# Expert-weight scale reduction moved from the self-attention loop to the transition between the two attention phases, and from PSUM bank 7 to bank 4

A Trainium2 kernel in raw Bass, reviewed for correctness before it was run.

## The reference

~~~python
import numpy as np
import jax
import jax.numpy as jnp
def _softmax(x, axis=-1):
    return jax.nn.softmax(x, axis=axis)
def _gelu(x):
    return jax.nn.gelu(x, approximate=True)
def _silu(x):
    return jax.nn.silu(x)
def _sigmoid(x):
    return jax.nn.sigmoid(x)
def _layernorm(x, axis=-1, eps=1e-05):
    m = jnp.mean(x, axis=axis, keepdims=True)
    v = jnp.var(x, axis=axis, keepdims=True)
    return (x - m) / jnp.sqrt(v + eps)
def _scatter_add(tgt, idx, src, axis=0):
    return tgt.at[idx].add(src)
def _segment_sum(src, seg, n):
    return jax.ops.segment_sum(src, seg, n)
kernel_name = 'mk_decoder_postln_d1_seqx_r8_6ca796'
def setup_inputs(seed: int=0):
    np.random.seed(seed)
    _w = jnp.asarray
    def _rec_inputs():
        import jax
        import jax.numpy as jnp
        _rk = jax.random.key(seed)
        x = 0.0003765 + 1 * jax.random.normal(jax.random.fold_in(_rk, 1), (32, 128, 128), jnp.float32)
        _lenS = 128 - jax.random.randint(jax.random.fold_in(_rk, 7), (32,), 0, max(1, 128 // 4) + 1, jnp.int32)
        _lenS2 = 128 - jax.random.randint(jax.random.fold_in(_rk, 8), (32,), 0, max(1, 128 // 4) + 1, jnp.int32)
        _ctx_1024P = jax.random.normal(jax.random.fold_in(_rk, 11), (32, 16, 128), jnp.float32)
        _ctx_1024c = jax.random.dirichlet(jax.random.fold_in(_rk, 511), 0.3 * jnp.ones((16,), jnp.float32), (32, 128))
        _ctx_1024t = jnp.einsum('bsk,bkd->bsd', _ctx_1024c, _ctx_1024P)
        _ctx_1024t = _ctx_1024t * jax.lax.rsqrt(jnp.mean(jnp.square(_ctx_1024t)) + 1e-12) * 0.953939
        ctx_1024 = -0.000292821 + 1.00034 * (_ctx_1024t + 0.3 * jax.random.normal(jax.random.fold_in(_rk, 611), (32, 128, 128), jnp.float32))
        _validS = jnp.arange(128)[None, :] < _lenS[:, None]
        _validS2 = jnp.arange(128)[None, :] < _lenS2[:, None]
        _causal = jnp.tril(jnp.ones((128, 128), dtype=bool))
        mask_BxS2_bf0 = jnp.logical_not(jnp.ones((32, 128), dtype=bool))
        return (x, ctx_1024, mask_BxS2_bf0)
    x, ctx_1024, mask_BxS2_bf0 = _rec_inputs()
    def _L0_attn_setup():
        import jax, jax.numpy as jnp
        import numpy as np
        EPS = 1e-05
        N_HEADS = 16
        def _rmsnorm(x):
            return x * jax.lax.rsqrt(jnp.mean(x * x, axis=-1, keepdims=True) + 1e-06)
        def _act_quant(x):
            s = 127.0 / jnp.clip(jnp.max(jnp.abs(x), axis=-1, keepdims=True), EPS)
            xq = jnp.clip(jnp.round(x * s), -128, 127) / s
            return x + jax.lax.stop_gradient(xq - x)
        def _weight_quant(w):
            s = 1.0 / jnp.clip(jnp.mean(jnp.abs(w)), EPS)
            wq = jnp.clip(jnp.round(w * s), -1, 1) / s
            return w + jax.lax.stop_gradient(wq - w)
        def bitlinear(x, w):
            xq = _act_quant(_rmsnorm(x))
            wq = _weight_quant(w)
            return jnp.einsum('bsd,ed->bse', xq, wq)
        key = jax.random.key(seed)
        kx, kq, kk, kv, ko = jax.random.split(key, 5)
        B, S, D = (2, 512, 128)
        return {'x': jax.random.normal(kx, (B, S, D), dtype=jnp.float32), 'wq': jax.random.normal(kq, (D, D), dtype=jnp.float32) * 0.02, 'wk': jax.random.normal(kk, (D, D), dtype=jnp.float32) * 0.02, 'wv': jax.random.normal(kv, (D, D), dtype=jnp.float32) * 0.02, 'wo': jax.random.normal(ko, (D, D), dtype=jnp.float32) * 0.02}
    _L0_attn_all = _L0_attn_setup()
    _L0_attn_in = {k: v for k, v in _L0_attn_all.items() if k in ('wq', 'wk', 'wv', 'wo')}
    del _L0_attn_all
    def _L0_xattn_setup():
        import jax, jax.numpy as jnp
        import numpy as np
        NUM_HEADS = 16
        key = jax.random.key(seed)
        ks = jax.random.split(key, 8)
        B, S, D = (2, 256, 128)
        scale = 1.0 / np.sqrt(D)
        return {'v': jax.random.normal(ks[0], (B, S, D), jnp.float32), 'k': jax.random.normal(ks[1], (B, S, D), jnp.float32), 'q': jax.random.normal(ks[2], (B, S, D), jnp.float32), 'mask': jnp.zeros((B, S), dtype=bool), 'Wq': jax.random.normal(ks[3], (D, D), jnp.float32) * scale, 'bq': jnp.zeros((D,), jnp.float32), 'Wk': jax.random.normal(ks[4], (D, D), jnp.float32) * scale, 'bk': jnp.zeros((D,), jnp.float32), 'Wv': jax.random.normal(ks[5], (D, D), jnp.float32) * scale, 'bv': jnp.zeros((D,), jnp.float32)}
    _L0_xattn_all = _L0_xattn_setup()
    _L0_xattn_in = {k: v for k, v in _L0_xattn_all.items() if k in ('Wq', 'bq', 'Wk', 'bk', 'Wv', 'bv')}
    del _L0_xattn_all
    def _L0_ffn_setup():
        import jax, jax.numpy as jnp
        import numpy as np
        B, S, D, F, E = (2, 256, 128, 512, 8)
        LN_EPS = 1e-05
        def _layer_norm(x, gamma, beta):
            mu = jnp.mean(x, axis=-1, keepdims=True)
            var = jnp.mean(jnp.square(x - mu), axis=-1, keepdims=True)
            return (x - mu) * jax.lax.rsqrt(var + LN_EPS) * gamma + beta
        key = jax.random.key(seed)
        ks = jax.random.split(key, 8)
        def xavier(k, shape):
            fan_in, fan_out = (shape[-1], shape[-2])
            a = jnp.sqrt(6.0 / (fan_in + fan_out))
            return jax.random.uniform(k, shape, jnp.float32, -a, a)
        return {'tgt': jax.random.normal(ks[0], (B, S, D), jnp.float32), 'Wr': xavier(ks[1], (E, D)), 'br': jnp.zeros((E,), jnp.float32), 'W1': xavier(ks[2], (E, F, D)), 'b1': jnp.zeros((E, F), jnp.float32), 'W2': xavier(ks[3], (E, D, F)), 'b2': jnp.zeros((E, D), jnp.float32), 'gamma': jnp.ones((D,), jnp.float32), 'beta': jnp.zeros((D,), jnp.float32)}
    _L0_ffn_all = _L0_ffn_setup()
    _L0_ffn_in = {k: v for k, v in _L0_ffn_all.items() if k in ('Wr', 'br', 'W1', 'b1', 'W2', 'b2', 'gamma', 'beta')}
    del _L0_ffn_all
    return {'x': x, 'ctx_1024': ctx_1024, 'mask_BxS2_bf0': mask_BxS2_bf0, 'L0_attn_wq': _L0_attn_in['wq'], 'L0_attn_wk': _L0_attn_in['wk'], 'L0_attn_wv': _L0_attn_in['wv'], 'L0_attn_wo': _L0_attn_in['wo'], 'L0_xattn_Wq': _L0_xattn_in['Wq'], 'L0_xattn_bq': _L0_xattn_in['bq'], 'L0_xattn_Wk': _L0_xattn_in['Wk'], 'L0_xattn_bk': _L0_xattn_in['bk'], 'L0_xattn_Wv': _L0_xattn_in['Wv'], 'L0_xattn_bv': _L0_xattn_in['bv'], 'L0_ffn_Wr': _L0_ffn_in['Wr'], 'L0_ffn_br': _L0_ffn_in['br'], 'L0_ffn_W1': _L0_ffn_in['W1'], 'L0_ffn_b1': _L0_ffn_in['b1'], 'L0_ffn_W2': _L0_ffn_in['W2'], 'L0_ffn_b2': _L0_ffn_in['b2'], 'L0_ffn_gamma': _L0_ffn_in['gamma'], 'L0_ffn_beta': _L0_ffn_in['beta']}
def reference(x, ctx_1024, mask_BxS2_bf0, L0_attn_wq, L0_attn_wk, L0_attn_wv, L0_attn_wo, L0_xattn_Wq, L0_xattn_bq, L0_xattn_Wk, L0_xattn_bk, L0_xattn_Wv, L0_xattn_bv, L0_ffn_Wr, L0_ffn_br, L0_ffn_W1, L0_ffn_b1, L0_ffn_W2, L0_ffn_b2, L0_ffn_gamma, L0_ffn_beta):
    import jax
    import jax.numpy as jnp
    def _L0_attn_ref(x, wq, wk, wv, wo):
        import jax, jax.numpy as jnp
        import numpy as np
        EPS = 1e-05
        N_HEADS = 16
        def _rmsnorm(x):
            return x * jax.lax.rsqrt(jnp.mean(x * x, axis=-1, keepdims=True) + 1e-06)
        def _act_quant(x):
            s = 127.0 / jnp.clip(jnp.max(jnp.abs(x), axis=-1, keepdims=True), EPS)
            xq = jnp.clip(jnp.round(x * s), -128, 127) / s
            return x + jax.lax.stop_gradient(xq - x)
        def _weight_quant(w):
            s = 1.0 / jnp.clip(jnp.mean(jnp.abs(w)), EPS)
            wq = jnp.clip(jnp.round(w * s), -1, 1) / s
            return w + jax.lax.stop_gradient(wq - w)
        def bitlinear(x, w):
            xq = _act_quant(_rmsnorm(x))
            wq = _weight_quant(w)
            return jnp.einsum('bsd,ed->bse', xq, wq)
        B, S, D = x.shape
        H = N_HEADS
        Dh = D // H
        q = bitlinear(x, wq).reshape(B, S, H, Dh)
        k = bitlinear(x, wk).reshape(B, S, H, Dh)
        v = bitlinear(x, wv).reshape(B, S, H, Dh)
        scores = jnp.einsum('bshd,bstd->bsht', q, k) / Dh ** 0.5
        attn = jax.nn.softmax(scores, axis=-1)
        ctx = jnp.einsum('bsht,bstd->bshd', attn, v)
        ctx = jnp.swapaxes(ctx, 1, 2).reshape(B, S, D)
        return bitlinear(ctx, wo)
    def _L0_xattn_ref(v, k, q, mask, Wq, bq, Wk, bk, Wv, bv):
        import jax, jax.numpy as jnp
        import numpy as np
        NUM_HEADS = 16
        B, Sq, D = q.shape
        H = NUM_HEADS
        hd = D // H
        def proj(x, W, b):
            y = jnp.einsum('bsd,ed->bse', x, W) + b
            return y.reshape(B, -1, H, hd).transpose(0, 2, 1, 3)
        qh = proj(q, Wq, bq)
        kh = proj(k, Wk, bk)
        vh = proj(v, Wv, bv)
        scores = jnp.einsum('bhqd,bhkd->bhqk', qh, kh) / jnp.sqrt(jnp.asarray(hd, jnp.float32))
        m = mask[:, None, None, :]
        scores = jnp.where(m, -jnp.inf, scores)
        w = jax.nn.softmax(scores, axis=-1)
        w = jnp.where(m, 0.0, w)
        out = jnp.einsum('bhqk,bhkd->bhqd', w, vh)
        return out.transpose(0, 2, 1, 3).reshape(B, Sq, D)
    def _L0_ffn_ref(tgt, Wr, br, W1, b1, W2, b2, gamma, beta):
        import jax, jax.numpy as jnp
        import numpy as np
        B, S, D, F, E = (2, 256, 128, 512, 8)
        LN_EPS = 1e-05
        def _layer_norm(x, gamma, beta):
            mu = jnp.mean(x, axis=-1, keepdims=True)
            var = jnp.mean(jnp.square(x - mu), axis=-1, keepdims=True)
            return (x - mu) * jax.lax.rsqrt(var + LN_EPS) * gamma + beta
        logits = jnp.einsum('bsd,ed->bse', tgt, Wr) + br
        top_v, top_i = jax.lax.top_k(logits, 2)
        top_w = jax.nn.softmax(top_v, axis=-1)
        n_exp = logits.shape[-1]
        router_w = jnp.sum(jax.nn.one_hot(top_i, n_exp, dtype=top_w.dtype) * top_w[..., None], axis=-2)
        h = jnp.einsum('bsd,efd->bsef', tgt, W1) + b1
        h = jax.nn.relu(h)
        o = jnp.einsum('bsef,edf->bsed', h, W2) + b2
        tgt2 = jnp.einsum('bsed,bse->bsd', o, router_w)
        return _layer_norm(tgt + tgt2, gamma, beta)
    x = _layernorm(x + _L0_attn_ref(x, L0_attn_wq, L0_attn_wk, L0_attn_wv, L0_attn_wo), axis=-1)
    x = _layernorm(x + _L0_xattn_ref(ctx_1024, ctx_1024, x, mask_BxS2_bf0, L0_xattn_Wq, L0_xattn_bq, L0_xattn_Wk, L0_xattn_bk, L0_xattn_Wv, L0_xattn_bv), axis=-1)
    x = _layernorm(x + _L0_ffn_ref(x, L0_ffn_Wr, L0_ffn_br, L0_ffn_W1, L0_ffn_b1, L0_ffn_W2, L0_ffn_b2, L0_ffn_gamma, L0_ffn_beta), axis=-1)
    return x
_drawn_inputs = setup_inputs
def setup_inputs(seed=0):
    import zlib
    import numpy as np
    out = dict(_drawn_inputs(seed))
    spreads = {'L0_xattn_bq': (0.0, 0.271),
     'L0_xattn_bk': (0.0, 2.0),
     'L0_xattn_bv': (0.0, 0.1),
     'L0_ffn_br': (0.0, 0.1),
     'L0_ffn_b1': (0.0, 0.1),
     'L0_ffn_b2': (0.0, 0.1),
     'L0_ffn_gamma': (1.0, 0.2),
     'L0_ffn_beta': (0.0, 0.1)}
    factors = {'L0_attn_wq': 6.594, 'L0_attn_wk': 7.563}
    for name, (base, spread) in spreads.items():
        noise = np.random.default_rng([zlib.crc32(name.encode()), seed]).standard_normal(out[name].shape)
        drawn = base * np.exp(spread * noise) if base else spread * noise
        out[name] = jnp.asarray(drawn.astype(out[name].dtype))
    for name, factor in factors.items():
        out[name] = (out[name] * factor).astype(out[name].dtype)
    return out
~~~

## The kernel before

This version passed the check below.

Parts that the change does not touch are left out, as marked.

~~~python
from contextlib import ExitStack
import concourse.bass as bass
from concourse import mybir
def decoder_layer(nc, x, ctx_1024, mask, wq, wk, wv, wo, Wq, bq, Wk, bk, Wv, bv,
                  Wr, br, W1, b1, W2, b2, gamma, beta, out):
    F32, BF16, F16 = mybir.dt.float32, mybir.dt.bfloat16, mybir.dt.float16
    U8, U32, I32 = mybir.dt.uint8, mybir.dt.uint32, mybir.dt.int32
    ALU, ACT, AX = mybir.AluOpType, mybir.ActivationFunctionType, mybir.AxisListType
    B, P, D = x.shape
    H, HD = 16, D // 16
    E, F = W1.shape[0], W1.shape[1]
    FC = F // P
    TB = 4
    T = B // TB
    NT = TB * P
    HS = 64
    HR = P // HS
    HG = H // HR
    X_SCALE = 8.0
    NEG = -1e30
    ROUND = 1.5 * 2.0 ** 23
    A_STEPS = 70
    A_POOL_STEPS = 16
    GROUPS = ((0, 4), (4, T))
    U = 2 * P
    CAP = [NT * (end - first) for first, end in GROUPS]
    BASE = [E * NT * first for first, end in GROUPS]
    NUS = [2 * NT * (end - first) // U + E - 1 for first, end in GROUPS]
    NU = sum(NUS)
    UNUSED = E * B * P
    RW = D + 16
    PR = 8
    XD, OD, KD = 5, 3, 8
    FIRST_FINAL = NUS[0] + 5
    PADS = 4 * TB + 1
    CREDIT = 16
    ctx = ExitStack()
    with ctx:
        def sb(name, shape, dt=F32):
            return ctx.enter_context(nc.sbuf_tensor(name, shape, dt))
        counters = []
        def sem(name):
            s = ctx.enter_context(nc.semaphore(name))
# ... lines 44 to 57 left out
        X = sb("X", [P, B + TB, D])
        Y = sb("Y", [P, B, D])
# ... lines 60 to 74 left out
        W_T = sb("W_T", [P, 3, D])
# ... lines 76 to 111 left out
        PS = ctx.enter_context(nc.psum_tensor("PS", [P, 8, 512], F32))
        x_sq = ctx.enter_context(nc.semaphore("x_sq"))
        x_ms = ctx.enter_context(nc.semaphore("x_ms"))
        x_rms = ctx.enter_context(nc.semaphore("x_rms"))
        x_scaled = ctx.enter_context(nc.semaphore("x_scaled"))
        w1_in = ctx.enter_context(nc.semaphore("w1_in"))
        w_int_ready = ctx.enter_context(nc.semaphore("w_int_ready"))
        wr_ready = ctx.enter_context(nc.semaphore("wr_ready"))
        w_ready = ctx.enter_context(nc.semaphore("w_ready"))
        w_scaled = ctx.enter_context(nc.semaphore("w_scaled"))
        w_top_turned = ctx.enter_context(nc.semaphore("w_top_turned"))
        w_top_ready = ctx.enter_context(nc.semaphore("w_top_ready"))
        w_top_spread = ctx.enter_context(nc.semaphore("w_top_spread"))
        small_psum = ctx.enter_context(nc.semaphore("small_psum"))
        small_ready = ctx.enter_context(nc.semaphore("small_ready"))
        wT_psum = ctx.enter_context(nc.semaphore("wT_psum"))
        w_high = ctx.enter_context(nc.semaphore("w_high"))
        x0_in = ctx.enter_context(nc.semaphore("x0_in"))
        x_in = ctx.enter_context(nc.semaphore("x_in"))
        w_in = ctx.enter_context(nc.semaphore("w_in"))
        xw_in = ctx.enter_context(nc.semaphore("xw_in"))
        ffn_in = ctx.enter_context(nc.semaphore("ffn_in"))
        consts = ctx.enter_context(nc.semaphore("consts"))
        route_consts = ctx.enter_context(nc.semaphore("route_consts"))
        first_psum = ctx.enter_context(nc.semaphore("first_psum"))
        w_sums_ready = ctx.enter_context(nc.semaphore("w_sums_ready"))
        w_pairs_ready = ctx.enter_context(nc.semaphore("w_pairs_ready"))
        w_intT_ready = ctx.enter_context(nc.semaphore("w_intT_ready"))
        w_abs_ready = ctx.enter_context(nc.semaphore("w_abs_ready"))
        w_split = ctx.enter_context(nc.semaphore("w_split"))
        b1_psum = ctx.enter_context(nc.semaphore("b1_psum"))
        dve_chain = ctx.enter_context(nc.semaphore("dve_chain"))
        pool_chain = ctx.enter_context(nc.semaphore("pool_chain"))
# ... lines 145 to 161 left out
        SQ = H * H * HD + D
        TC = D + H
        pair_sq = sb("pair_sq", [P, 2, SQ])
        prod2 = sb("prod2", [P, 2, H * TC])
        QK = pair_sq[:].rearrange("p a b -> p (a b)").bitcast(BF16)[:, 0:8 * H * HS].rearrange(
            "p (a b c d) -> p a b c d", a=4, b=2, c=H)
        QKT = prod2[:].rearrange("p a b -> p (a b)").bitcast(BF16)[:, 0:8 * HG * P].rearrange(
# ... lines 169 to 193 left out
        shuffle = nc.dram_tensor("shuffle", [B, H, P, HD], F32, kind="Internal").ap()
# ... lines 195 to 229 left out
        HO = 8 * (HD + 1)
        VF = 8 * (HO + HD + 1)
# ... lines 232 to 238 left out
        PT = W1_raw[:].rearrange("p (a h) q -> p a h q", a=2)
# ... lines 240 to 313 left out
        xs = nc.dram_tensor("xs", [E * B * P + U, RW], F32, kind="Internal").ap()
        ys = nc.dram_tensor("ys", [2 * B * P + NU * U, D], F32, kind="Internal").ap()
# ... lines 316 to 340 left out
        xT_bias_set = ctx.enter_context(nc.semaphore("xT_bias_set"))
        rows_preset = ctx.enter_context(nc.semaphore("rows_preset"))
        padded = ctx.enter_context(nc.semaphore("padded"))
        pad_ready = ctx.enter_context(nc.semaphore("pad_ready"))
        shift2_ready = ctx.enter_context(nc.semaphore("shift2_ready"))
        xT_psum = ctx.enter_context(nc.semaphore("xT_psum"))
        xT_ready = ctx.enter_context(nc.semaphore("xT_ready"))
        lg_psum = ctx.enter_context(nc.semaphore("lg_psum"))
        lg_copied = ctx.enter_context(nc.semaphore("lg_copied"))
        gap_ready = ctx.enter_context(nc.semaphore("gap_ready"))
        eg_ready = ctx.enter_context(nc.semaphore("eg_ready"))
        pick_ready = ctx.enter_context(nc.semaphore("pick_ready"))
        rank_psum = ctx.enter_context(nc.semaphore("rank_psum"))
        rank_read = ctx.enter_context(nc.semaphore("rank_read"))
        run_ready = ctx.enter_context(nc.semaphore("run_ready"))
        spot_ready = ctx.enter_context(nc.semaphore("spot_ready"))
        x_hi_ready = ctx.enter_context(nc.semaphore("x_hi_ready"))
        x_lo_ready = ctx.enter_context(nc.semaphore("x_lo_ready"))
        posted = [ctx.enter_context(nc.semaphore(f"posted{n}")) for n in range(2)]
        count_psum = ctx.enter_context(nc.semaphore("count_psum"))
        count_read = ctx.enter_context(nc.semaphore("count_read"))
        tab_ready = ctx.enter_context(nc.semaphore("tab_ready"))
        unit_in = [ctx.enter_context(nc.semaphore(f"unit_in{n}")) for n in range(XD)]
        ids_ready = ctx.enter_context(nc.semaphore("ids_ready"))
        t_psum = ctx.enter_context(nc.semaphore("t_psum"))
        xuT_ready = ctx.enter_context(nc.semaphore("xuT_ready"))
        h_psum = ctx.enter_context(nc.semaphore("h_psum"))
        h_hi_ready = ctx.enter_context(nc.semaphore("h_hi_ready"))
        h_lo_ready = ctx.enter_context(nc.semaphore("h_lo_ready"))
        o_psum = ctx.enter_context(nc.semaphore("o_psum"))
        ou_ready = ctx.enter_context(nc.semaphore("ou_ready"))
        sent = [ctx.enter_context(nc.semaphore(f"sent{n}")) for n in range(OD)]
        yrow_in = [ctx.enter_context(nc.semaphore(f"yrow_in{n}")) for n in range(4)]
        y_summed = ctx.enter_context(nc.semaphore("y_summed"))
        x2_beta = ctx.enter_context(nc.semaphore("x2_beta"))
        shift3_ready = ctx.enter_context(nc.semaphore("shift3_ready"))
        n3_ready = ctx.enter_context(nc.semaphore("n3_ready"))
        shift4_ready = ctx.enter_context(nc.semaphore("shift4_ready"))
        ve3_ready = ctx.enter_context(nc.semaphore("ve3_ready"))
        rstd3_ready = ctx.enter_context(nc.semaphore("rstd3_ready"))
        ve4_ready = ctx.enter_context(nc.semaphore("ve4_ready"))
        rstd4_ready = ctx.enter_context(nc.semaphore("rstd4_ready"))
        o4_ready = ctx.enter_context(nc.semaphore("o4_ready"))
        stored = [ctx.enter_context(nc.semaphore(f"stored{n}")) for n in range(4)]
# ... lines 385 to 528 left out
        def _(pool):
# ... lines 530 to 534 left out
            ch(pool.memset(sel[:], 1.0))
            pool.memset(ones[:], 1.0).then_inc(consts, 1)
            pool.memset(half[:], -0.5).then_inc(consts, 1)
            ch.settle()
# ... lines 539 to 541 left out
            pool.iota(eiota[:], pattern=[[0, TB], [1, E]], base=0, channel_multiplier=0,
                      allow_small_or_imprecise_dtypes=True).then_inc(consts, 1)
            ch(pool.memset(diag[:], 0.0))
            ch.settle()
# ... lines 546 to 584 left out
            pool.iota(unit_no[:], pattern=[[1, NUS[0]]], base=0, channel_multiplier=0,
                      allow_small_or_imprecise_dtypes=True).then_inc(route_consts, 1)
            def prepare_pads():
                after(pool, s1_ready, B)
# ... lines 589 to 757 left out
        def _(pe):
            pe.wait_ge(consts, 7)
            pe.wait_ge(w_sums_ready, 1)
            pe.matmul(PS[:, 0, 0:4], ones[:], w_abs[:], start=True, stop=True).then_inc(first_psum, 1)
            pe.transpose(PS[:, 1, 0:B], mask_f[:], ident[0:B, 0:B]).then_inc(first_psum, 1)
            pe.wait_ge(w_int_ready, 1)
            for n in range(4):
                last = pe.transpose(PS[:, 2, n * 64:n * 64 + 64].bitcast(BF16), w_int[:, n, :], ident16[:])
            last.then_inc(first_psum, 1)
            def expert(g):
# ... lines 768 to 773 left out
                banks = expert_banks(g)
                for n in range(4):
                    c = 4 * g + n
                    pe.matmul(PS[:, banks[0], n * P:(n + 1) * P], W1_raw[:, c, :], ident[:], start=True, stop=False)
                    pe.matmul(PS[:, banks[0], n * P:(n + 1) * P], w_last[:, c:c + 1].broadcast_to((P, P)), minus_ident[:],
                              start=False, stop=True)
                    last = pe.transpose(PS[:, banks[1], n * P:(n + 1) * P], W2_raw[:, g, n * P:(n + 1) * P], ident[:])
                last.then_inc(wT_psum, 1)
            def turn_x(t):
                after(pe, xq_ready, t + 1)
                after(pe, z1_ready, t - 2)
                after(pe, xqT_ready, t)
                if isinstance(t, int) and t == 2:
                    pe.wait_ge(w_scaled, 1)
                for i in range(TB):
                    last = pe.transpose(PS[:, 7, i * 64:i * 64 + 64].bitcast(BF16), xq[:, i, :], ident16[:])
                last.then_inc(xqT_psum, 1)
            def turn_y(t):
                after(pe, yq_ready, t + 1)
                after(pe, xqT_ready, min(t + 3, T + 1) if isinstance(t, int) else t + 3)
                for i in range(TB):
                    last = pe.transpose(PS[:, 7, i * 64:i * 64 + 64].bitcast(BF16), yq[:, i, :], ident16[:])
                last.then_inc(yqT_psum, 1)
            def a_slot(u, parity, there, j):
                k = TB * u + j
                if there(0):
                    if j == 0:
                        if isinstance(u, int) and u == 0:
                            pe.wait_ge(w_intT_ready, 1)
                            pe.wait_ge(w_pairs_ready, 1)
                        after(pe, xqT_ready, u + 1)
                    after(pe, pair_ready, 2 * k - 1)
                    for n in range(2):
                        last = pe.matmul(PS[:, n, :], xqT[:, parity, j, :], w_pairs[:, 512 * n:512 * (n + 1)],
                                         start=True, stop=True)
                    last.then_inc(pair_psum, 1)
                    after(pe, v1_ready, k)
                    after(pe, pair_ready, 2 * k)
                    pe.matmul(PS[:, 4, 0:2 * D], xqT[:, parity, j, :],
                              w_intT[:, 1:3, :].rearrange("p a d -> p (a d)"), start=True, stop=True).then_inc(v_psum, 1)
                    for n in range(2, 4):
                        last = pe.matmul(PS[:, n, :], xqT[:, parity, j, :], w_pairs[:, 512 * n:512 * (n + 1)],
                                         start=True, stop=True)
                    last.then_inc(pair_psum, 1)
                if j == 2 and there(2):
                    after(pe, yqT_ready, u - 1)
                    for i in range(TB):
                        last = pe.matmul(PS[:, 7, i * D:(i + 1) * D], yqT[:, i, :], w_intT[:, 3, :],
                                         start=True, stop=True)
                    last.then_inc(wo_psum, 1)
                if j == 3 and there(0):
                    if isinstance(u, int) and u == 0:
                        pe.wait_ge(small_ready, 1)
                        pe.wait_ge(w_ready, 1)
                    turn_x(u + 1)
                l, i = divmod(j - 3, TB)
                if there(-l):
                    after(pe, av_prod, k - 2)
                    after(pe, hctx_ready, k - 3)
                    for t in range(H):
                        last = pe.matmul(PS[:, 6, 0:TC], ident[:], prod2[:, i % 2, TC * t:TC * (t + 1)],
                                         start=(t == 0), stop=(t == H - 1))
                    last.then_inc(hctx_psum, 1)
                if j == 1 and there(2) and there(0):
                    turn_y(u - 2)
                if isinstance(u, int) and u == 0 and j == 2:
                    pe.wait_ge(w1_in, 16 * 4)
                    pe.transpose(PS[:, 7, 0:E * FC], b1_rows[:], ident[0:E * FC, 0:E * FC]).then_inc(b1_psum, 1)
                    pe.wait_ge(wr_ready, 1)
                    pe.transpose(PS[:, 7, 64:64 + E], Wr_raw[:], ident[0:E, 0:E])
                    pe.wait_ge(xw_in, 16 * 8)
                    for n in range(3):
                        last = pe.transpose(PS[:, 7, (n + 1) * D:(n + 2) * D], W_raw[:, n, :], ident[:])
                    last.then_inc(small_psum, 1)
                if isinstance(u, int) and u == 1 and j == 2:
                    pe.wait_ge(w_abs_ready, 1)
                    after(pe, xqT_ready, 2)
                    pe.transpose(PS[0:2, 7, 0:P], w_top_abs[:], ident[:]).then_inc(w_top_turned, 1)
                    pe.wait_ge(w_top_ready, 1)
                    pe.matmul(PS[:, 7, 0:2], ones[0:2, :], w_top_diag[:], start=True, stop=True).then_inc(w_top_spread, 1)
            turn_x(0)
            turns(pe, 2, a_slot)
            def turn_tile(t):
                after(pe, x2_ready, t + 1)
                need(pe, rank_read, t)
                for i in range(TB):
                    last = pe.transpose(PS[:, 6, i * P:(i + 1) * P], X[:, TB * t + i, :], ident[:])
                last.then_inc(xT_psum, 1)
            def score_experts(t):
                pe.wait_ge(xT_ready, t + 1)
                if t == 0:
                    pe.wait_ge(xT_bias_set, 1)
                    pe.wait_ge(route_consts, 6)
                for i in range(TB):
                    last = pe.matmul(PS[:, 6, i * E:(i + 1) * E], xT[:, i * P:(i + 1) * P], Wr_T[:],
                                     start=True, stop=True)
                last.then_inc(lg_psum, 1)
            def rank(t):
                pe.wait_ge(pick_ready, t + 1)
                need(pe, run_ready, t)
                ranks = PS[:, 6, 0:TB * E].rearrange("p (a e) -> p a e", a=TB)
                pe.matmul(ranks, tri16[:], mask16[:], start=True, stop=False)
                for i in range(1, TB):
                    pe.matmul(ranks[:, i:TB, :], ones16[:], mask16[:, 0:TB - i, :], start=False, stop=False)
                pe.matmul(ranks, ones16[:], run16[:, group_of(t), :].unsqueeze(1).broadcast_to((P, TB, E)),
                          start=False, stop=True).then_inc(rank_psum, 1)
            def count(g):
                pe.wait_ge(run_ready, GROUPS[g][1])
                pe.matmul(PS[:, 6, 0:E], ones16[:], run16[:, g, :], start=True, stop=True).then_inc(count_psum, 1)
            def b_slot(u, parity, there, j):
                def spread(bank, j, side, ready):
# ... lines 885 to 889 left out
                def half_scores(a, left, right, used, ready):
                    for g in range(HG // 2):
                        for r in range(HR):
                            rows = slice(HS * r, HS * r + used)
                            last = pe.matmul(PS[:, 2 * a + r, g * P:(g + 1) * P], left[rows, HG // 2 * a + g, :],
                                             right[rows, HG // 2 * a + g, :], start=True, stop=True)
                    last.then_inc(ready, 1)
                def route_step(j):
# ... lines 898 to 918 left out
                if there(-l):
# ... lines 920 to 931 left out
                    if j == 3 and u == GROUPS[0][1] + 3:
                        pe.wait_ge(count_read, 1)
                    pe.matmul(PS[:, 6, 0:D], x1T[:, i, :], W_T[:, 0, :], start=True, stop=True)
                    pe.matmul(PS[:, 6, D:3 * D], cT[:, i, :], W_T[:, 1:3, :].rearrange("p a d -> p (a d)"),
                              start=True, stop=True).then_inc(proj_psum, 1)
                if there(-((j - 7) // TB)):
                    after(pe, outT_ready, k - 5)
                    for a in range(2):
                        last = pe.transpose(PS[:, 7, a * HO:(a + 1) * HO], outT[:, a * P:(a + 1) * P],
                                            ident[0:HO, 0:HO])
                    last.then_inc(out_psum, 1)
                l, i = divmod(j - 4, TB)
# ... lines 944 to 975 left out
                if j == 2 and u == GROUPS[0][1] + 3:
                    after(pe, qkv_copied, min(k + 1, B))
                    count(0)
                half_outputs(0)
                l, i = divmod(j - 2, TB)
                if there(-l):
                    after(pe, qmT_ready, k - 2)
                    spread(4, i, 0, qT_psum)
                half_shifted(1)
                half_outputs(1)
                if j == 0 and there(0):
                    if u == 0:
                        after(pe, v1_ready, B)
                        after(pe, s1_ready, B)
                    after(pe, x1_ready, u + 1)
                    after(pe, qT_ready, TB * u - 1)
                    for i in range(TB):
                        last = pe.transpose(PS[:, 4, i * P:(i + 1) * P], X[:, TB * u + i, :], ident[:])
                    last.then_inc(x1T_psum, 1)
                    after_dma(pe, ctx_in, u + 1)
                    after(pe, kT_ready, TB * u - 1)
                    for i in range(TB):
                        last = pe.transpose(PS[:, 5, i * P:(i + 1) * P], cs[:, i, :], ident[:])
                    last.then_inc(cT_psum, 1)
            one_slot(a_slot, T, 0)
            expert(0)
            expert(1)
            one_slot(a_slot, T, 1)
            expert(2)
            expert(3)
            turn_y(T - 2)
            one_slot(b_slot, 0, 0)
            one_slot(a_slot, T, 2)
            expert(4)
            expert(5)
            one_slot(a_slot, T, 3)
            one_slot(b_slot, 0, 1)
            expert(6)
            expert(7)
# ... lines 1015 to 1031 left out
            def up(j, e):
# ... lines 1033 to 1035 left out
                for c in range(FC):
                    h = PS[:, 2 * (j % 2) + c // 2, (c % 2) * U:(c % 2 + 1) * U]
                    w_hi = W1_hi[:].rearrange("p (e c) f -> p e c f", e=E)[:, bass.ds(e, 1), c, :]
                    w_lo = W1_lo[:].rearrange("p (e c) f -> p e c f", e=E)[:, bass.ds(e, 1), c, :]
                    pe.matmul(h, w_hi, x_hi, start=True, stop=False)
                    pe.matmul(h, w_hi, x_lo, start=False, stop=False)
                    last = pe.matmul(h, w_lo, x_hi, start=False, stop=True)
                    if c % 2:
                        last.then_inc(h_psum, 1)
            def down(j, e):
                pe.wait_ge(h_lo_ready, 2 * (j + 1))
                need(pe, ou_ready, j - 1)
                for s in range(2):
                    o = PS[:, 4 + j % 2, s * D:(s + 1) * D]
                    tokens = slice(s * P, (s + 1) * P)
                    pe.matmul(o, sel[:, bass.ds(e, 1), :], b2_rows[:], start=True, stop=False)
                    for c in range(FC):
                        w_hi = W2_hi[:].rearrange("p (e c) d -> p e c d", e=E)[:, bass.ds(e, 1), c, :]
# ... lines 1054 to 1085 left out
        def _(act):
# ... lines 1087 to 1095 left out
            def high_weights(g):
                if g == 0:
                    act.wait_ge(w_scaled, 1)
                banks = expert_banks(g)
                act.wait_ge(wT_psum, g + 1)
# ... lines 1101 to 1113 left out
            def copy_xT(t, parity):
                after(act, xqT_psum, t + 1)
                after(act, pair_psum, 2 * TB * (t - 1))
                act.copy(xqT[:, parity].rearrange("p a d -> p (a d)"), PS[:, 7, 0:256].bitcast(BF16)).then_inc(xqT_ready, 1)
            def a_slot(u, parity, there, j):
                first = isinstance(u, int) and u == 0
# ... lines 1120 to 1138 left out
                if there(0):
# ... lines 1140 to 1144 left out
                    after(act, av_prod, k - 3)
                    act.copy(v1[:, j, :], PS[:, 4, D:2 * D]).then_inc(v1_ready, 1)
                    after(act, pair_psum, 2 * k + 2)
                    act.activation(pair_sq[:, j % 2, 1024:SQ], PS[:].rearrange("p a b -> p (a b)")[:, 1024:SQ], ACT.Square
# ... lines 1149 to 1351 left out
        def _(dve):
# ... lines 1353 to 1359 left out
            settle()
            dve.tensor_reduce(w_abs[:], w_raw[:], AX.X, ALU.add, apply_absolute_value=True).then_inc(w_sums_ready, 1)
            dve.wait_ge(x0_in, 16)
            step(dve.tensor_reduce(amax1[:, 0:TB], X[:, 0:TB, :], AX.X, ALU.max, apply_absolute_value=True))
            dve.wait_ge(x_sq, 1)
            dve.tensor_scalar(ssq1[:, 0:TB], ssq1[:, 0:TB], 1.0 / D, 1e-6, ALU.mult, ALU.add).then_inc(x_ms, 1)
            dve.wait_ge(first_psum, 2)
            step(dve.tensor_scalar(w_mean[:], PS[:, 0, 0:4], 1.0 / (D * D), 1e-5, ALU.mult, ALU.max))
            step(dve.tensor_scalar(mask_neg[:], PS[:, 1, 0:B], NEG, None, ALU.mult))
            settle()
# ... lines 1370 to 1374 left out
            settle()
            dve.tensor_scalar(w_int[:], w_t[:], 1.0, -1.0, ALU.min, ALU.max).then_inc(w_int_ready, 1)
            step(dve.tensor_tensor(w_qk[:], w_mean[:, 0:1], w_mean[:, 1:2], ALU.mult))
            def x_scales(first, end):
                b = slice(first, end)
                step(dve.tensor_tensor(clip1[:, b], amax1[:, b], rms1[:, b], ALU.mult))
                settle()
                step(dve.tensor_scalar(clip1[:, b], clip1[:, b], 1e-5, None, ALU.max))
                settle()
                step(dve.reciprocal(rec1[:, b], clip1[:, b]))
# ... lines 1385 to 1411 left out
            def largest_weights(n):
                if n == 0:
                    dve.wait_ge(w_ready, 1)
                    dve.wait_ge(ffn_in, 16 * 4)
                    step(dve.tensor_reduce(w_top[:, 0:1], W1_raw[:].rearrange("p a d -> p (a d)"), AX.X, ALU.max,
                                           apply_absolute_value=True))
                    return
                g = slice(E // 2 * (n - 1), E // 2 * n)
                step(dve.tensor_reduce(w_top[:, n:n + 1], W2_raw[:, g, :].rearrange("p a d -> p (a d)"), AX.X, ALU.max,
                                       apply_absolute_value=True))
                if n == 2:
                    settle()
                    step(dve.tensor_reduce(w_top_abs[:, 1:2], w_top[:, 1:3], AX.X, ALU.max))
                    step(dve.tensor_copy(w_top_abs[:, 0:1], w_top[:, 0:1]))
                    settle()
                    dve.tensor_scalar(w_top_abs[:], w_top_abs[:], 1e-12, None, ALU.max).then_inc(w_abs_ready, 1)
            def join_largest():
                dve.wait_ge(w_top_turned, 1)
                step(dve.tensor_reduce(w_top_all[:], PS[0:2, 7, 0:P], AX.X, ALU.max))
                settle()
                dve.tensor_scalar(w_top_diag[:], ident[0:2, 0:2], w_top_all[:], None, ALU.mult).then_inc(w_top_ready, 1)
            def weight_scales():
                dve.wait_ge(w_top_spread, 1)
                scale_bits, top_bits = w_scale[:].bitcast(I32), w_top_abs[:].bitcast(I32)
                step(dve.tensor_copy(w_top_abs[:], PS[:, 7, 0:2]))
                settle()
                step(dve.tensor_scalar(top_bits, top_bits, 0xFF << 23, None, ALU.bitwise_and))
                settle()
                for n, target in enumerate((3, 9)):
                    step(dve.tensor_scalar(scale_bits[:, n:n + 1], top_bits[:, n:n + 1], -1.0,
                                           float((254 + target) << 23), ALU.mult, ALU.add))
                settle()
                dve.tensor_scalar(b2_scale[:], w_scale[:, 0:1], w_scale[:, 1:2], X_SCALE, ALU.mult, ALU.mult
                                  ).then_inc(w_scaled, 1)
            def spread_biases():
                dve.wait_ge(w_scaled, 1)
                step(dve.reciprocal(o_scale[:], b2_scale[:]))
                step(dve.tensor_scalar(b2_rep[:], b2_rep[:], b2_scale[0:3 * E, :], None, ALU.mult))
# ... lines 1450 to 1459 left out
                dve.wait_ge(route_consts, 6)
                step(dve.tensor_reduce(part_of[:], diag[:], AX.X, ALU.add))
                settle()
                step(dve.tensor_scalar(b2_sum[:, 0, :], b2_parts[:, 0, :], part_of[0:3 * E, 0:1], None, ALU.mult))
# ... lines 1464 to 1496 left out
            def a_slot(u, parity, there, j):
                first = isinstance(u, int) and u == 0
                k = TB * u + j
                if first and j == 0:
                    pair_weights()
                    center_router()
                    dve.wait_ge(x_in, 16)
                    step(dve.tensor_reduce(amax1[:, TB:B], X[:, TB:B, :], AX.X, ALU.max, apply_absolute_value=True))
                l4, i4 = divmod(j - 4, TB)
                if there(-l4):
# ... lines 1507 to 1514 left out
                if j == 1 and there(2):
                    after(dve, clip2_ready, u - 1)
                    after(dve, rs2_ready, u - 2)
                    step(dve.tensor_reduce(inv2[:], clips[:], AX.X, ALU.max))
                    settle()
                    dve.reciprocal(s2[:], inv2[:]).then_inc(s2_ready, 1)
                l1, i1 = divmod(j - 1, TB)
                if there(-l1):
# ... lines 1523 to 1525 left out
                    for first_sum, end_sum, total in ((0, D, sums[:, 0:D]), (D, 2 * D, sums[:, D:2 * D]), (2 * D, 2 * D + H, k2[:])):
                        step(dve.tensor_reduce(total,
                                               pair_sq[:, i1 % 2, HD * first_sum:HD * end_sum].rearrange("p (c d) -> p c d", d=HD),
                                               AX.X, ALU.add))
                    settle()
                    step(dve.tensor_tensor(heads_of(sums), heads_of(sums),
                                           k2[:].unsqueeze(1).broadcast_to((P, H, H)), ALU.subtract))
                    settle()
                    step(dve.tensor_reduce(S1m[:], heads_of(sums), AX.X, ALU.max))
                    settle()
                    after(dve, e1_ready, k - 2)
                    dve.tensor_tensor(heads_of(S1d[:, i1 % 2, :]), heads_of(sums), bc(S1m[:], H), ALU.subtract
                                      ).then_inc(s1_ready, 1)
                if j == 0 and there(2):
                    after_dma(dve, y_in, TB * (u - 1))
                    after(dve, clip2_ready, u - 2)
                    dve.tensor_reduce(amax2[:], Y[:, tile(u - 2), :], AX.X, ALU.max, apply_absolute_value=True
                                      ).then_inc(amax2_ready, 1)
                if j == 2 and there(2):
# ... lines 1545 to 1563 left out
                    dve.tensor_scalar(ssq1[:, TB:B], ssq1[:, TB:B], 1.0 / D, 1e-6, ALU.mult, ALU.add).then_inc(x_ms, 1)
                if first and j == 2:
                    dve.wait_ge(x_rms, 2)
                    x_scales(TB, B)
                if first and j == 3:
                    place_biases()
                    largest_weights(0)
                if isinstance(u, int) and u == 1:
                    if j == 0:
                        largest_weights(1)
                    if j == 1:
                        largest_weights(2)
                    if j == 2:
                        join_largest()
                        weight_scales()
            turns(dve, 2, a_slot, ch, A_STEPS)
            def second_stats(u):
                after(dve, att_ready, TB * (u - 1))
                after(dve, x1_ready, u - 1)
                after(dve, x2_ready, u - 2)
                step(dve.tensor_tensor(z2[:], att2[:], X[:, tile(u - 2), :], ALU.add))
                settle()
                norm_stats(z2, bn2, mv2, ve2, ve2_ready)
            def second_norm(u):
                after(dve, rstd2_ready, u - 1)
                dve.scalar_tensor_tensor(shift2[:], mv2[:, :, 0], -1.0, rstd2[:], ALU.mult, ALU.mult
                                         ).then_inc(shift2_ready, 1)
            def pick_experts(t):
# ... lines 1592 to 1597 left out
                for i in range(TB):
                    step(dve.max(top[:, i, :], lg[:, i, :]))
                settle()
                dve.tensor_tensor(gap[:], top[:, :, 1], top[:, :, 0], ALU.subtract).then_inc(gap_ready, 1)
# ... lines 1602 to 1611 left out
            def place_rows(t):
# ... lines 1613 to 1616 left out
                dve.wait_ge(pick_ready, t + 1)
                step(dve.tensor_reduce(picked[:], mask16[:].rearrange("p a e -> p e a"), AX.X, ALU.add))
                dve.wait_ge(eg_ready, t + 1)
                step(dve.tensor_scalar(eg1[:], eg[:], 1.0, None, ALU.add))
# ... lines 1621 to 1629 left out
                dve.wait_ge(rank_read, t + 1)
                step(dve.tensor_reduce(spot[:], oh_spot[:], AX.X, ALU.add))
                settle()
                dve.tensor_copy(spot_u[:, t % 2], spot[:]).then_inc(spot_ready, 1)
            def schedule(g):
# ... lines 1635 to 1646 left out
                settle()
                step(dve.tensor_tensor_scan(ends[:], ones[:, 0:E], units[:], 0.0, ALU.mult, ALU.add))
                settle()
                step(dve.tensor_tensor(pasts, numbers.unsqueeze(2).broadcast_to((P, n, E)), ends_all, ALU.is_ge))
                settle()
                step(dve.tensor_reduce(own, pasts, AX.X, ALU.add))
                settle()
                step(dve.tensor_tensor(pasts, pasts, ends_all, ALU.mult))
                settle()
                step(dve.tensor_reduce(firsts, pasts, AX.X, ALU.max))
                step(dve.tensor_scalar(used, own, E - 0.5, None, ALU.is_lt))
                settle()
# ... lines 1659 to 1671 left out
            def b_slot(u, parity, there, j):
                k = TB * u + j - 1
                def half_max(a):
                    if there(-((j - 3) // TB)):
                        after(dve, score_psum, 2 * (k - 2) + a + 1)
                        dve.tensor_reduce(half_heads(m2[:], a), banks(a).rearrange("p r (g t) -> p r g t", t=P),
                                          AX.X, ALU.max).then_inc(max_done, 1)
                half_max(0)
                l, i = divmod(j - 1, TB)
# ... lines 1681 to 1688 left out
                if there(-l):
                    after(dve, out_psum, k - 5)
                    o = PS[:, 7, 0:H * (HD + 1)].rearrange("p (h d) -> p h d", h=H)
                    step(dve.tensor_scalar(sum2[:], o[:, :, HD], 1e-30, None, ALU.max))
                    settle()
                    step(dve.reciprocal(rsum2[:], sum2[:]))
# ... lines 1695 to 1718 left out
                if there(2) and u != T + 1:
                    if j == 2:
                        second_stats(u)
                    if j == 3:
                        second_norm(u)
                if route_turn(u) and j == 1:
                    pick_experts(u - 3)
                if route_turn(u) and j == 3:
                    place_rows(u - 3)
                if j == 2 and u == GROUPS[0][1] + 3:
                    schedule(0)
            one_slot(a_slot, T, 0)
            low_weights(0)
            low_weights(1)
            one_slot(a_slot, T, 1)
            low_weights(2)
            low_weights(3)
            one_slot(b_slot, 0, 0)
            one_slot(a_slot, T, 2)
            one_slot(a_slot, T, 3)
            low_weights(4)
            low_weights(5)
            one_slot(b_slot, 0, 1)
            low_weights(6)
            low_weights(7)
# ... lines 1744 to 1765 left out
            def h_low(j, q):
                dve.wait_ge(h_hi_ready, 2 * j + q + 1)
                dve.scalar_tensor_tensor(h_lo[j % 2][:, 2 * q:2 * q + 2, :].rearrange("p a b -> p (a b)"),
                                         PS[:, 2 * (j % 2) + q, :], 0.0,
                                         h_hi[j % 2][:, 2 * q:2 * q + 2, :].rearrange("p a b -> p (a b)"),
                                         ALU.max, ALU.subtract).then_inc(h_lo_ready, 1)
            def sum_rows(t):
                z = zb[t % 4]
# ... lines 1774 to 1842 left out
_INS = ["x", "ctx_1024", "mask_BxS2_bf0", "L0_attn_wq", "L0_attn_wk", "L0_attn_wv", "L0_attn_wo",
        "L0_xattn_Wq", "L0_xattn_bq", "L0_xattn_Wk", "L0_xattn_bk", "L0_xattn_Wv", "L0_xattn_bv",
        "L0_ffn_Wr", "L0_ffn_br", "L0_ffn_W1", "L0_ffn_b1", "L0_ffn_W2", "L0_ffn_b2", "L0_ffn_gamma", "L0_ffn_beta"]
def kernel(**inputs):
# ... lines 1847 to 1852 left out
    for name in _INS:
        a = _np.ascontiguousarray(inputs[name])
        arrays[f"in_{name}_dram"] = a
        args.append(nc.dram_tensor(f"in_{name}_dram", a.shape, _mybir.dt.from_np(a.dtype), kind="ExternalInput").ap())
    args.append(nc.dram_tensor("out_dram", inputs["x"].shape, _mybir.dt.float32, kind="ExternalOutput").ap())
# ... lines 1858 to 1861 left out
~~~

## The change

The power-of-two scales for the expert weights need one maximum across all partitions, found by a PE transpose, a DVE reduction and a small PE matmul that spreads the result. This version takes that round trip out of turn 1 of the self-attention loop, where PE had to stop twice for DVE and then hold `turn_x(2)` until bank 7 was free. The transpose is now issued after the last full turn and the spreading matmul after `expert(0)`, both in bank 4, which the V projections no longer need. The first cross-attention slot waits for `w_scaled` before it reuses the bank.

~~~diff
--- before.py
+++ after.py
@@ -782,10 +782,8 @@
             def turn_x(t):
                 after(pe, xq_ready, t + 1)
                 after(pe, z1_ready, t - 2)
                 after(pe, xqT_ready, t)
-                if isinstance(t, int) and t == 2:
-                    pe.wait_ge(w_scaled, 1)
                 for i in range(TB):
                     last = pe.transpose(PS[:, 7, i * 64:i * 64 + 64].bitcast(BF16), xq[:, i, :], ident16[:])
                 last.then_inc(xqT_psum, 1)
             def turn_y(t):
@@ -844,14 +842,8 @@
                     pe.wait_ge(xw_in, 16 * 8)
                     for n in range(3):
                         last = pe.transpose(PS[:, 7, (n + 1) * D:(n + 2) * D], W_raw[:, n, :], ident[:])
                     last.then_inc(small_psum, 1)
-                if isinstance(u, int) and u == 1 and j == 2:
-                    pe.wait_ge(w_abs_ready, 1)
-                    after(pe, xqT_ready, 2)
-                    pe.transpose(PS[0:2, 7, 0:P], w_top_abs[:], ident[:]).then_inc(w_top_turned, 1)
-                    pe.wait_ge(w_top_ready, 1)
-                    pe.matmul(PS[:, 7, 0:2], ones[0:2, :], w_top_diag[:], start=True, stop=True).then_inc(w_top_spread, 1)
             turn_x(0)
             turns(pe, 2, a_slot)
             def turn_tile(t):
                 after(pe, x2_ready, t + 1)
@@ -984,9 +976,9 @@
                 half_shifted(1)
                 half_outputs(1)
                 if j == 0 and there(0):
                     if u == 0:
-                        after(pe, v1_ready, B)
+                        pe.wait_ge(w_scaled, 1)
                         after(pe, s1_ready, B)
                     after(pe, x1_ready, u + 1)
                     after(pe, qT_ready, TB * u - 1)
                     for i in range(TB):
@@ -996,10 +988,15 @@
                     after(pe, kT_ready, TB * u - 1)
                     for i in range(TB):
                         last = pe.transpose(PS[:, 5, i * P:(i + 1) * P], cs[:, i, :], ident[:])
                     last.then_inc(cT_psum, 1)
+            pe.wait_ge(w_abs_ready, 1)
+            after(pe, v1_ready, B)
+            pe.transpose(PS[0:2, 4, 0:P], w_top_abs[:], ident[:]).then_inc(w_top_turned, 1)
             one_slot(a_slot, T, 0)
             expert(0)
+            pe.wait_ge(w_top_ready, 1)
+            pe.matmul(PS[:, 4, 0:2], ones[0:2, :], w_top_diag[:], start=True, stop=True).then_inc(w_top_spread, 1)
             expert(1)
             one_slot(a_slot, T, 1)
             expert(2)
             expert(3)
@@ -1426,15 +1423,15 @@
                     settle()
                     dve.tensor_scalar(w_top_abs[:], w_top_abs[:], 1e-12, None, ALU.max).then_inc(w_abs_ready, 1)
             def join_largest():
                 dve.wait_ge(w_top_turned, 1)
-                step(dve.tensor_reduce(w_top_all[:], PS[0:2, 7, 0:P], AX.X, ALU.max))
+                step(dve.tensor_reduce(w_top_all[:], PS[0:2, 4, 0:P], AX.X, ALU.max))
                 settle()
                 dve.tensor_scalar(w_top_diag[:], ident[0:2, 0:2], w_top_all[:], None, ALU.mult).then_inc(w_top_ready, 1)
             def weight_scales():
                 dve.wait_ge(w_top_spread, 1)
                 scale_bits, top_bits = w_scale[:].bitcast(I32), w_top_abs[:].bitcast(I32)
-                step(dve.tensor_copy(w_top_abs[:], PS[:, 7, 0:2]))
+                step(dve.tensor_copy(w_top_abs[:], PS[:, 4, 0:2]))
                 settle()
                 step(dve.tensor_scalar(top_bits, top_bits, 0xFF << 23, None, ALU.bitwise_and))
                 settle()
                 for n, target in enumerate((3, 9)):
@@ -1572,11 +1569,8 @@
                     if j == 0:
                         largest_weights(1)
                     if j == 1:
                         largest_weights(2)
-                    if j == 2:
-                        join_largest()
-                        weight_scales()
             turns(dve, 2, a_slot, ch, A_STEPS)
             def second_stats(u):
                 after(dve, att_ready, TB * (u - 1))
                 after(dve, x1_ready, u - 1)
@@ -1727,8 +1721,10 @@
                     place_rows(u - 3)
                 if j == 2 and u == GROUPS[0][1] + 3:
                     schedule(0)
             one_slot(a_slot, T, 0)
+            join_largest()
+            weight_scales()
             low_weights(0)
             low_weights(1)
             one_slot(a_slot, T, 1)
             low_weights(2)
~~~

## The check

The check is the build for the chip, then a run in the instruction-level simulator with its race detector on. The run must end, and the outputs must be finite and agree with the reference within bounds. The ways it can end:

A. it passes
B. a data race: two accesses to the same memory (SBUF, PSUM or DRAM) that nothing orders, a PSUM bank conflict among them
C. a semaphore race: a wait that different increments can meet, or an increment or clear that is not ordered with a wait and can change what the wait sees
D. deadlock or hang: instructions wait on each other for ever, whether the build finds the cycle, the simulator stops, or the run times out
E. NaN or inf turns up in an output or on the way
F. wrong values: finite, but they differ from the reference by more than the check allows
G. a read of memory that was never written or still holds another tile's data, or an access out of bounds
H. the build refuses the kernel: no space, an operand or instruction that the hardware rules do not allow, or a check of the builder such as low-precision accumulation
I. the chip stops the program with an error

## The review, before the run

**Bank 4, new transpose (least trusted).** PE now runs `after(pe, v1_ready, B)` and then `pe.transpose(PS[0:2, 4, 0:P], w_top_abs[:], ident[:])`. The question is who still reads bank 4.

In the loop, PE writes `PS[:, 4, 0:2 * D]`. Columns 128–255 hold V, which ACT reads with `act.copy(v1[:, j, :], PS[:, 4, D:2 * D])` and signals on `v1_ready`. Columns 0–127 have a different reader. ACT's second Square takes flat columns `1024:SQ`, and SQ = 16·16·8 + 128 = 2176. That covers bank 2 (1024–1535), bank 3 (1536–2047) and bank 4 columns 0–127 (2048–2175).

This Square comes after the V copy in ACT's stream and after `after(act, pair_psum, 2 * k + 2)`. For the last token, k = 31, `v1_ready` reaches 32 before the Square has read bank 4. The transpose writes exactly columns 0–127 of partitions 0–1, so the bytes overlap.

The loop itself guards both readers: `after(pe, v1_ready, k)` and `after(pe, pair_ready, 2 * k)`. At k = 31 the latter only asks for 62, which covers token 30. The new transpose would need `pair_ready` ≥ 64, or `s1_ready` ≥ 32.

**Could another PE wait supply that order?** These are PE's remaining visible waits in slot 31, after its matmuls:
- `turn_x(8)` waits for `xq_ready` 9, `z1_ready` 6 and `xqT_ready` 8. These concern the next tile's quantised input, older output rows and the previous copy.
- The head sums wait for `av_prod` 29 and `hctx_ready` 28, so only for tokens up to 28.
- `w_abs_ready` comes from DVE in turn 1.

DVE consumes token 31's squares in `one_slot(a_slot, T, 0)`, and PE issues the transpose before its own copy of that slot. The old first use of bank 4 in the next phase waited for both `v1_ready` and `s1_ready` at B. `s1_ready` stays in `b_slot`, which is too late for this write.

The head-sum matmuls may delay PE long enough for the values to come out right, but delay is not order. The Trainium skill's page on PSUM also says that PE and ACT must be kept apart per bank and quadrant, so the hazard is also a possible bank collision.

**Rest of the bank 4 chain.** Safe. DVE reads the transpose after `w_top_turned`. PE's spreading matmul waits for `w_top_ready`. DVE's copy waits for `w_top_spread`. `b_slot` waits for `w_scaled` before the x1 transposes overwrite the bank. Dropping `v1_ready` there is harmless, since PE has already waited for it.

**`w_top_abs` overwritten in place.** Safe: `weight_scales` follows `join_largest`, which waits until PE has read it.

**Deadlock.** PE order is transpose, slot (T,0), `expert(0)`, wait for `w_top_ready`. DVE order is slot (T,0), `join_largest`, `weight_scales`, `low_weights(0)`. ACT's `high_weights(0)` waits for `w_scaled`, and `expert(0)` should not need its result. No cycle is visible. A hidden early wait for `w_scaled` inside the loop would hang, but the visible waits are in `high_weights`, `spread_biases` and `b_slot`.

**Counts.** `w_top_turned`, `w_top_ready`, `w_top_spread` and `w_scaled` each still rise once. Turn 1 on DVE issues fewer chain steps than before.

**Bank 7.** All four of the scale reduction's accesses to the old location are gone, so dropping the `turn_x(2)` wait is sound.

**Shapes and numerics.** Transpose, reduction and spread keep their shapes, dtypes and formulas. The scales are the same if ordering holds.

**Expert banks.** `expert_banks` is not shown. Banks 4 and 5 are next taken by `b_slot` without an expert-related wait, so the experts most likely use banks 0–3.

Chances: A 13%, B 76%, C 2%, D 4%, E 1%, F 2%, G 1%, H 1%, I 0%.

Forecast: B

## The result

The version failed with a data race.

~~~text
PsumBankConflict: PSUM bank conflict (core 0): PE WRITE(PS) and the earlier Activation READ(PS) both use PSUM bank 4, partitions 0-31, and nothing orders them: the earlier instruction is Activation instruction #300 and engine PE is only synchronized with Activation instructions through #299. Two engines may not access one 2048-byte PSUM bank within the same 32-partition quadrant at the same time, reads included and whether or not their bytes overlap (here partitions 0-127 on Activation and 0-1 on PE): the bank is one single-ported RAM per partition and the hardware does not arbitrate. On trn2 the NEFF runs to completion and NRT reports TRAINIUM_NC_ERROR_TYPE_PSUM_COLLISION (NRT_EXEC_COMPLETED_WITH_ERR, code 1004), a colliding read can return corrupted data and a colliding Activation or DVE write is mostly dropped; measured for every pairing of a PE write, an Activation read or write and a DVE read or write in one block, clean across quadrants and across banks. Order the two with a semaphore wait, or put them on different banks. (neuron-cc's scheduler fences such pairs, in a pass concourse does not run; Tile serializes the accesses to each PSUM bank.)
Prior Instruction I-12601 : ACT Activation wait:S[pair_psum]>=R[Activation_tmp_12598] out=[dt.float32@pair_sq_set+3200:[[4352, 128], [1, 1152]]] in=[dt.float32@PS_set+1024:[[4096, 128], [1, 1152]], 0, 1, 0] func=ActivationFunctionType.Square  update:S[pair_ready]++1
Current Instruction I-3068 :  PE Matmult wait:S[v1_ready]>=48 out=[dt.float32@PS_set+2048:[[4096, 2], [1, 128]]] in=[dt.float32@ident_set:[[128, 128], [1, 128]], dt.float32@w_top_abs_set:[[2, 128], [1, 2]]] start_tensor_calc=True stop_tensor_calc=True is_transpose=True tile_size=(128, 32) tile_position=(0, 0)  update:S[w_top_turned]++1
~~~

## The repair

A later version passed the same check. Against the failing version:

~~~diff
--- before.py
+++ after.py
@@ -984,19 +984,19 @@
                     for i in range(TB):
                         last = pe.transpose(PS[:, 4, i * P:(i + 1) * P], X[:, TB * u + i, :], ident[:])
                     last.then_inc(x1T_psum, 1)
                     after_dma(pe, ctx_in, u + 1)
                     after(pe, kT_ready, TB * u - 1)
                     for i in range(TB):
                         last = pe.transpose(PS[:, 5, i * P:(i + 1) * P], cs[:, i, :], ident[:])
                     last.then_inc(cT_psum, 1)
             pe.wait_ge(w_abs_ready, 1)
-            after(pe, v1_ready, B)
+            after(pe, pair_ready, 2 * B)
             pe.transpose(PS[0:2, 4, 0:P], w_top_abs[:], ident[:]).then_inc(w_top_turned, 1)
             one_slot(a_slot, T, 0)
             expert(0)
             pe.wait_ge(w_top_ready, 1)
             pe.matmul(PS[:, 4, 0:2], ones[0:2, :], w_top_diag[:], start=True, stop=True).then_inc(w_top_spread, 1)
             expert(1)
             one_slot(a_slot, T, 1)
             expert(2)
             expert(3)
~~~

## Why

**Who reads bank 4 in the self-attention loop.** PE writes K and V there with `pe.matmul(PS[:, 4, 0:2 * D], ...)`, and in the printed lines ACT reads the bank twice.

- The copy `act.copy(v1[:, j, :], PS[:, 4, D:2 * D])` takes V and raises `v1_ready`.
- After it comes the Square with input `[:, 1024:SQ]`. SQ = 16·16·8 + 128 = 2176, so it reads flat columns 1024 to 2175. Bank 4 starts at 2048, so columns 0 to 127 of that bank are included. The tool's record gives the same range: input `PS_set+1024` with 1152 elements, and `update:S[pair_ready]++1`.

**The fault.** The moved transpose is guarded only by these lines:

`pe.wait_ge(w_abs_ready, 1)`
`after(pe, v1_ready, B)`

`v1_ready` reaches its last count when the V copy of k = 31 ends. The Square of k = 31 is still to come on ACT. PE passes the wait and writes `PS[0:2, 4, 0:P]`, which is flat columns 2048 to 2175 on partitions 0 and 1, so even the bytes overlap the read.

**How the message comes about.** It says PE is synchronised with Activation instructions only through #299, and the earlier instruction is #300. In the code the Square directly follows the V copy, so #299 fits the copy and #300 the Square. The Square's output offset 3200 equals 2176 + 1024, which is slot `j % 2` = 1. That agrees with k = 31, where j = 3.

The printed wait is `S[v1_ready]>=48`, while B is 32. `CREDIT = 16` would account for the difference if `after` adds it. That helper's lines are left out, so this is an inference.

**How the loop and the old code avoided it.** Inside the loop PE waits for both `v1_ready` at k and `pair_ready` at 2·k before it reuses bank 4. At k = 31 that `pair_ready` wait asks for 62, which covers only the Squares through k = 30. The old first use of the bank in the next phase waited for `v1_ready` and `s1_ready` at B. `s1_ready` comes from DVE after it has summed the squares. The change carried only `v1_ready` to the new, earlier use.

**The repair.** One line changes: `after(pe, v1_ready, B)` becomes `after(pe, pair_ready, 2 * B)`. The loop's waits show two `pair_ready` increments per k, so 64 is reached when the second Square of k = 31 ends. The V copy stands before that Square in ACT's own stream, so the one wait also covers it, and the passing run accepts the pair. This is a real cure: the write now waits for the last of the readers seen in the printed lines.

**Lines with no part in the fault.**
- The removed `w_scaled` wait in `turn_x`.
- The removed turn-1 block.
- The `w_scaled` wait in `b_slot`.
- The changed DVE reads.
- The place of the spreading matmul after `expert(0)`.

All of these stand unchanged in the version that passed.

**Not settled.** Whether the two accesses met in time, or changed a value, in the simulated run is not shown. The record holds only the race report. Waiting for `s1_ready` at B in the same place might also serve (not run).

## On a chip

Yes, if the two accesses overlap in time: the skill's PSUM page records that a PE write and an ACT read in one bank and quadrant raise `PSUM_COLLISION`, end with status 1004 and mostly give the reader wrong data. By the code, a PE write that merely lands before the read would also spoil the K squares on partitions 0 and 1 for k = 31. Whether PE's earlier work would keep the two apart on a real chip is not shown.

## The review in hindsight

The forecast and the cause were right. The deciding step was to work out the Square's range from SQ = 2176 and find that it "covers bank 2 (1024–1535), bank 3 (1536–2047) and bank 4 columns 0–127 (2048–2175)". That shows a second ACT reader of the bank, which `v1_ready` does not cover.

The review then checked the loop's own `pair_ready` wait and found that it stops at 62. It went through PE's remaining visible waits to see whether any of them gave the order indirectly. It named `pair_ready` ≥ 64, which is the wait the repair uses.

One wording is loose. It calls k a token, while `X` is `[P, B + TB, D]`, so k is a batch entry with 128 positions on the partitions. Nothing in the argument depends on it.

## What to carry to other kernels

When a use of a PSUM bank is moved to a new bank or an earlier place, list every reader and writer of that bank on other engines from the actual column ranges, flattened views that run across bank borders included. Then check that each of them is ordered with the new use; the wait whose name matches the data may not cover them all. A loop's guards may cover only the trips before the current one, as here, so check whether code placed straight after the loop has to supply the wait for the last trip itself. If the old first use waited on two semaphores, work out what each protected before carrying over only one.
